# Allocation helper and shared-state object of the whole program rewritten as plain classes

A Trainium2 kernel in raw Bass, reviewed for correctness before it was run.

## The reference

~~~python
import numpy as np
import jax
import jax.numpy as jnp
def _softmax(x, axis=-1):
    return jax.nn.softmax(x, axis=axis)
def _gelu(x):
    return jax.nn.gelu(x, approximate=True)
def _silu(x):
    return jax.nn.silu(x)
def _sigmoid(x):
    return jax.nn.sigmoid(x)
def _layernorm(x, axis=-1, eps=1e-05):
    m = jnp.mean(x, axis=axis, keepdims=True)
    v = jnp.var(x, axis=axis, keepdims=True)
    return (x - m) / jnp.sqrt(v + eps)
def _scatter_add(tgt, idx, src, axis=0):
    return tgt.at[idx].add(src)
def _segment_sum(src, seg, n):
    return jax.ops.segment_sum(src, seg, n)
kernel_name = 'mk_perceiver_d1_seqx_r4_0cb857'
def setup_inputs(seed: int=0):
    np.random.seed(seed)
    _w = jnp.asarray
    def _rec_inputs():
        import jax
        import jax.numpy as jnp
        _rk = jax.random.key(seed)
        x = 7.22e-05 + 1 * jax.random.normal(jax.random.fold_in(_rk, 1), (128, 32, 256), jnp.float32)
        _lenS = 32 - jax.random.randint(jax.random.fold_in(_rk, 7), (128,), 0, max(1, 32 // 4) + 1, jnp.int32)
        _lenS2 = 257 - jax.random.randint(jax.random.fold_in(_rk, 8), (128,), 0, max(1, 257 // 4) + 1, jnp.int32)
        _ctx_1024P = jax.random.normal(jax.random.fold_in(_rk, 11), (128, 16, 256), jnp.float32)
        _ctx_1024c = jax.random.dirichlet(jax.random.fold_in(_rk, 511), 0.3 * jnp.ones((16,), jnp.float32), (128, 257))
        _ctx_1024t = jnp.einsum('bsk,bkd->bsd', _ctx_1024c, _ctx_1024P)
        _ctx_1024t = _ctx_1024t * jax.lax.rsqrt(jnp.mean(jnp.square(_ctx_1024t)) + 1e-12) * 0.953939
        ctx_1024 = 4.13588e-05 + 0.999923 * (_ctx_1024t + 0.3 * jax.random.normal(jax.random.fold_in(_rk, 611), (128, 257, 256), jnp.float32))
        return (x, ctx_1024)
    x, ctx_1024 = _rec_inputs()
    def _L0_xattn_setup():
        import jax, jax.numpy as jnp
        import numpy as np
        EMBED_DIM = 256
        B, QL, KL = (4, 512, 512)
        key = jax.random.key(seed)
        k1, k2, k3, k4 = jax.random.split(key, 4)
        hidden_states = jax.random.normal(k1, (B, QL, EMBED_DIM), dtype=jnp.float32)
        decoder_hidden_states = jax.random.normal(k2, (B, KL, EMBED_DIM), dtype=jnp.float32)
        Wq = jax.random.normal(k3, (EMBED_DIM, EMBED_DIM), dtype=jnp.float32) * (1.0 / np.sqrt(EMBED_DIM))
        Wkv = jax.random.normal(k4, (EMBED_DIM, 2 * EMBED_DIM), dtype=jnp.float32) * (1.0 / np.sqrt(EMBED_DIM))
        return {'hidden_states': hidden_states, 'decoder_hidden_states': decoder_hidden_states, 'Wq': Wq, 'Wkv': Wkv}
    _L0_xattn_all = _L0_xattn_setup()
    _L0_xattn_in = {k: v for k, v in _L0_xattn_all.items() if k in ('Wq', 'Wkv')}
    del _L0_xattn_all
    def _L0_attn_setup():
        import jax, jax.numpy as jnp
        import numpy as np
        GAMMA = 0.96875
        key = jax.random.key(seed)
        kx, kq, kk, kv = jax.random.split(key, 4)
        B, T, D = (4, 512, 256)
        x = jax.random.normal(kx, (B, T, D), dtype=jnp.float32)
        Wq = jax.random.normal(kq, (D, D), dtype=jnp.float32) * (1.0 / np.sqrt(D))
        Wk = jax.random.normal(kk, (D, D), dtype=jnp.float32) * (1.0 / np.sqrt(D))
        Wv = jax.random.normal(kv, (D, D), dtype=jnp.float32) * (1.0 / np.sqrt(D))
        return {'x': x, 'Wq': Wq, 'Wk': Wk, 'Wv': Wv}
    _L0_attn_all = _L0_attn_setup()
    _L0_attn_in = {k: v for k, v in _L0_attn_all.items() if k in ('Wq', 'Wk', 'Wv')}
    del _L0_attn_all
    def _L0_ffn_setup():
        import jax, jax.numpy as jnp
        import numpy as np
        D_MODEL = 256
        D_FF = 1024
        N_ZONES = 8
        TOP_K = 3
        ROUTER_H = 64
        BATCH = 16
        SEQ = 512
        key = jax.random.key(seed)
        ks = jax.random.split(key, 8)
        s = lambda *dims: 1.0 / np.sqrt(dims[-2] if len(dims) > 1 else dims[-1])
        x = jax.random.normal(ks[0], (BATCH, SEQ, D_MODEL), dtype=jnp.float32)
        W1 = jax.random.normal(ks[1], (D_MODEL, ROUTER_H), dtype=jnp.float32) / np.sqrt(D_MODEL)
        b1 = jnp.zeros((ROUTER_H,), dtype=jnp.float32)
        W2 = jax.random.normal(ks[2], (ROUTER_H, N_ZONES), dtype=jnp.float32) / np.sqrt(ROUTER_H)
        b2 = jnp.zeros((N_ZONES,), dtype=jnp.float32)
        Wa = jax.random.normal(ks[3], (N_ZONES, D_MODEL, D_FF), dtype=jnp.float32) / np.sqrt(D_MODEL)
        Wb = jax.random.normal(ks[4], (N_ZONES, D_FF, D_MODEL), dtype=jnp.float32) / np.sqrt(D_FF)
        return {'x': x, 'W1': W1, 'b1': b1, 'W2': W2, 'b2': b2, 'Wa': Wa, 'Wb': Wb}
    _L0_ffn_all = _L0_ffn_setup()
    _L0_ffn_in = {k: v for k, v in _L0_ffn_all.items() if k in ('W1', 'b1', 'W2', 'b2', 'Wa', 'Wb')}
    del _L0_ffn_all
    return {'x': x, 'ctx_1024': ctx_1024, 'L0_xattn_Wq': _L0_xattn_in['Wq'], 'L0_xattn_Wkv': _L0_xattn_in['Wkv'], 'L0_attn_Wq': _L0_attn_in['Wq'], 'L0_attn_Wk': _L0_attn_in['Wk'], 'L0_attn_Wv': _L0_attn_in['Wv'], 'L0_ffn_W1': _L0_ffn_in['W1'], 'L0_ffn_b1': _L0_ffn_in['b1'], 'L0_ffn_W2': _L0_ffn_in['W2'], 'L0_ffn_b2': _L0_ffn_in['b2'], 'L0_ffn_Wa': _L0_ffn_in['Wa'], 'L0_ffn_Wb': _L0_ffn_in['Wb']}
def reference(x, ctx_1024, L0_xattn_Wq, L0_xattn_Wkv, L0_attn_Wq, L0_attn_Wk, L0_attn_Wv, L0_ffn_W1, L0_ffn_b1, L0_ffn_W2, L0_ffn_b2, L0_ffn_Wa, L0_ffn_Wb):
    import jax
    import jax.numpy as jnp
    def _L0_xattn_ref(hidden_states, decoder_hidden_states, Wq, Wkv):
        import jax, jax.numpy as jnp
        import numpy as np
        EMBED_DIM = 256
        B, QL, KL = (4, 512, 512)
        d = Wq.shape[0]
        scale = 1.0 / np.sqrt(d)
        query = hidden_states @ Wq
        kv = decoder_hidden_states @ Wkv
        key, value = jnp.split(kv, 2, axis=-1)
        scores = jnp.einsum('bqd,bkd->bqk', query, key) * scale
        w = jax.nn.softmax(scores, axis=-1)
        return jnp.einsum('bqk,bkd->bqd', w, value)
    def _L0_attn_ref(x, Wq, Wk, Wv):
        import jax, jax.numpy as jnp
        import numpy as np
        GAMMA = 0.96875
        B, T, _ = x.shape
        D = Wq.shape[1]
        Q = jnp.einsum('bti,id->btd', x, Wq)
        K = jnp.einsum('bti,id->btd', x, Wk)
        V = jnp.einsum('bti,id->btd', x, Wv)
        gamma = jnp.asarray(GAMMA, x.dtype)
        m = jnp.einsum('btd,bt->td', K, V.sum(axis=-1))
        def step(s, mt):
            s_new = gamma * s + mt
            return (s_new, s_new)
        _, states = jax.lax.scan(step, jnp.zeros((D,), x.dtype), m[1:])
        S = jnp.concatenate([states[:1], states], axis=0)
        S = S.reshape(-1, T).T
        return S[None, :, :] * Q
    def _L0_ffn_ref(x, W1, b1, W2, b2, Wa, Wb):
        import jax, jax.numpy as jnp
        import numpy as np
        D_MODEL = 256
        D_FF = 1024
        N_ZONES = 8
        TOP_K = 3
        ROUTER_H = 64
        BATCH = 16
        SEQ = 512
        pooled = x.mean(axis=1)
        h = jnp.tanh(pooled @ W1 + b1)
        logits = h @ W2 + b2
        probs = jax.nn.softmax(logits, axis=-1)
        top_p, top_i = jax.lax.top_k(probs, TOP_K)
        top_w = top_p / top_p.sum(axis=-1, keepdims=True)
        onehot = jax.nn.one_hot(top_i, N_ZONES, dtype=x.dtype)
        w = jnp.einsum('bk,bke->be', top_w, onehot)
        zone_outputs = jnp.zeros_like(x)
        for e in range(N_ZONES):
            z = jax.nn.gelu(x @ Wa[e]) @ Wb[e]
            zone_outputs = zone_outputs + z * w[:, e, None, None]
        return x + zone_outputs
    x = x + _L0_xattn_ref(_layernorm(x, axis=-1), ctx_1024, L0_xattn_Wq, L0_xattn_Wkv)
    x = x + _L0_attn_ref(_layernorm(x, axis=-1), L0_attn_Wq, L0_attn_Wk, L0_attn_Wv)
    x = x + _L0_ffn_ref(_layernorm(x, axis=-1), L0_ffn_W1, L0_ffn_b1, L0_ffn_W2, L0_ffn_b2, L0_ffn_Wa, L0_ffn_Wb)
    return x
_drawn_inputs = setup_inputs
def setup_inputs(seed=0):
    import zlib
    import numpy as np
    out = dict(_drawn_inputs(seed))
    spreads = {'L0_ffn_b1': (0.0, 2.0), 'L0_ffn_b2': (0.0, 2.0)}
    factors = {'L0_ffn_W1': 23.738, 'L0_ffn_W2': 23.265, 'L0_ffn_Wa': 26.295, 'L0_ffn_Wb': 21.697}
    for name, (base, spread) in spreads.items():
        noise = np.random.default_rng([zlib.crc32(name.encode()), seed]).standard_normal(out[name].shape)
        drawn = base * np.exp(spread * noise) if base else spread * noise
        out[name] = jnp.asarray(drawn.astype(out[name].dtype))
    for name, factor in factors.items():
        out[name] = (out[name] * factor).astype(out[name].dtype)
    return out
~~~

## The kernel before

This version passed the check below.

Parts that the change does not touch are left out, as marked.

~~~python
from contextlib import ExitStack
from types import SimpleNamespace
import concourse.bass as bass
from concourse import mybir
F32 = mybir.dt.float32
I32 = mybir.dt.int32
ALU = mybir.AluOpType
ACT = mybir.ActivationFunctionType
AX = mybir.AxisListType
ds = bass.ds
P = 128
B, T, D = 128, 32, 256
KEYS = 257
DC = D // P
GB = P // T
NG = B // GB
NR = 4
EPS = 1e-5
SCALE = 1.0 / 16.0
GAMMA = 0.96875
E, TOP, HID, FF = 8, 3, 64, 1024
FC = FF // P
SLOTS = 16
TILES = (TOP * B + E * (SLOTS - 1)) // SLOTS
NSLOT = TILES * SLOTS
PAD = SLOTS * T
def wait_for(eng, sem, count):
    if isinstance(count, int) and count <= 0:
        return
    eng.wait_ge(sem, count)
def wait_alone(eng, sem, count, seen):
    if isinstance(count, int) and count <= 0:
        return
    eng.wait_ge(sem, count)
    eng.sem_inc(seen, 1)
def constants(nc, new, m):
    m.ident = new.sb("ident", [P, P])
    m.ones = new.sb("ones", [P, P])
    m.batch_mask = new.sb("batch_mask", [P, GB])
    m.time_mask = new.sb("time_mask", [P, T])
    m.minus_half = new.sb("minus_half", [P, 1])
    m.made = new.sem("made")
    m.seen, m.pool_seen = new.sem("seen"), new.sem("pool_seen")
    m.const_step = new.sem("const_step")
    n = [0]
    def build(pool):
        step = m.const_step
        def done(ins):
            n[0] += 1
            ins.then_inc(step, 1)
            pool.wait_ge(step, n[0])
        done(pool.memset(m.ident[:, :], 0.0))
        pool.affine_select(out=m.ident[:, :], in_=m.ident[:, :], compare_op=ALU.not_equal, fill=1.0,
                           base=0, pattern=[[-1, P]], channel_multiplier=1).then_inc(m.made, 1)
        pool.memset(m.ones[:, :], 1.0).then_inc(m.made, 1)
        done(pool.memset(m.minus_half[:, :], -0.5))
        done(pool.memset(m.batch_mask[:, :], 1.0))
        done(pool.affine_select(out=m.batch_mask[:, :], in_=m.batch_mask[:, :], compare_op=ALU.is_ge,
                                fill=0.0, base=0, pattern=[[-T, GB]], channel_multiplier=1))
        pool.affine_select(out=m.batch_mask[:, :], in_=m.batch_mask[:, :], compare_op=ALU.is_ge,
                           fill=0.0, base=T - 1, pattern=[[T, GB]], channel_multiplier=-1).then_inc(m.made, 1)
        done(pool.memset(m.time_mask[:, :], 0.0))
        for j in range(GB):
            last = pool.affine_select(out=m.time_mask[:, :], in_=m.time_mask[:, :], compare_op=ALU.not_equal,
                                      fill=1.0, base=-T * j, pattern=[[-1, T]], channel_multiplier=1)
            if j < GB - 1:
                done(last)
        last.then_inc(m.made, 1)
    m.build_constants = build
    m.const_steps = n
    m.all_made = 4
def attention(nc, new, m, psum, x, context, w):
    sb, sem = new.sb, new.sem
    ring = lambda name, shape, n=2: [sb(f"{name}{i}", shape) for i in range(n)]
    ident, x_all, ret_q = m.ident, m.x_all, m.ret_q
    ctx_rows = ring("ctx_rows", [P, GB, 2, D], NR)
    ctx_last = ring("ctx_last", [GB, D], NR)
    ctxT = ring("ctxT", [P, GB, DC, KEYS])
    xn = ring("xn", [P, D])
    xnT = ring("xnT_a", [P, DC, P])
    qT = ring("qT", [P, DC, P])
    probs = ring("probs", [P, KEYS])
    last_p = ring("last_p", [P, GB])
    pT = ring("pT", [P, 2, P])
    last_pT = ring("last_pT", [GB, P])
    pv = ring("pv", [P, D])
    pvT = ring("pvT", [P, DC, P])
    xn2 = ring("xn2", [P, D])
    xn2T = ring("xn2T", [P, DC, P])
    ev = ring("ev", [P, T])
    vprod, var_eps = sb("vprod", [P, D]), sb("var_eps", [P, 1])
    bn6a, bn2a, rstd_a = ring("bn6a", [P, 6]), ring("bn2a", [P, 2]), ring("rstd_a", [P, 1])
    bn6b, bn2b, rstd_b = ring("bn6b", [P, 6]), ring("bn2b", [P, 2]), ring("rstd_b", [P, 1])
    mx, nmx, rowsum, rinv, vs = (ring(n, [P, 1]) for n in ("mx", "nmx", "rowsum", "rinv", "vs"))
    x_wq, x_wkv = sb("x_wq", [P, DC, D]), sb("x_wkv", [P, DC, 2 * D])
    a_wq, a_wv = sb("a_wq", [P, DC, D]), sb("a_wv", [P, DC, D])
    w_T = ring("w_T", [P, 2, D], 3)
    qk = sb("qk", [P, DC, D])
    wv_sum = sb("wv_sum", [P, D])
    zero = sb("zero_a", [P, T])
    chunked = lambda bank, n: bank[:, 0:DC * n].rearrange("p (c n) -> p c n", c=DC)
    psC = psum[0:2]
    psT = chunked(psum[2], P)
    psX = chunked(psum[3], P)
    psS, psPV = psum[4][:, 0:KEYS], psum[4][:, 0:D]
    psP = psum[5]
    psL = psum[5][:, 3 * P:3 * P + DC * GB].rearrange("p (c b) -> p c b", c=DC)
    psY = psR = psum[6][:, 0:D]
    psU = psum[7][0:T, 0:D]
    w_in, x_first, x_rest = sem("w_in"), sem("x_first"), sem("x_rest")
    ctx_in = [sem(f"ctx_in{r}") for r in range(NR)]
    wT_done, wT_copied, w_product, w_product_copied = (
        sem(n) for n in ("wT_done", "wT_copied", "w_product", "w_product_copied"))
    seen, pool_seen = m.seen, m.pool_seen
    eps_a, eps_b = sem("eps_a"), sem("eps_b")
    st_a, ag_a, rs_a, st_b, ag_b, rs_b, mx_done, rinv_done, vs_done = (
        sem(n) for n in ("st_a", "ag_a", "rs_a", "st_b", "ag_b", "rs_b", "mx_done", "rinv_done", "vs_done"))
    xn_ready, xn_turned, xnT_ready, q_done, qT_ready = (
        sem(n) for n in ("xn_ready", "xn_turned", "xnT_ready", "q_done", "qT_ready"))
    ctx_turned = [sem(f"ctx_turned{j}") for j in range(GB)]
    ctxT_ready = [sem(f"ctxT_ready{j}") for j in range(GB)]
    last_turned, lastT_ready = sem("last_turned"), sem("lastT_ready")
    s_done, nmx_ready, p_ready, lp_ready, p_turned, pT_ready, lpT_ready = (
        sem(n) for n in ("s_done", "nmx_ready", "p_ready", "lp_ready", "p_turned", "pT_ready", "lpT_ready"))
    pv_done, pv_ready, pv_turned, pvT_ready, y_done, x2_ready = (
        sem(n) for n in ("pv_done", "pv_ready", "pv_turned", "pvT_ready", "y_done", "x2_ready"))
    xn2_ready, xn2_turned, xn2T_ready, r_done, r_copied, ev_ready, u_done = (
        sem(n) for n in ("xn2_ready", "xn2_turned", "xn2T_ready", "r_done", "r_copied", "ev_ready", "u_done"))
    m.psU = psU
    W_LOADS = 5
    X_CHUNKS = 8
    XC = NG // X_CHUNKS
    x_v = x.rearrange("(g p) d -> p g d", p=P)
    rows_v = context[:, 0:2 * P, :].rearrange("b (p c) d -> p b c d", c=2)
    last_v = context[:, 2 * P, :]
    def iterations(eng, step):
        for i in range(NR):
            step(i, i % NR, True, i >= 1, i >= 2)
        with eng.Fori(1, NG // NR) as k:
            for r in range(NR):
                step(k * NR + r, r, True, True, True)
        step(NG, 0, False, True, True)
        step(NG + 1, 1, False, False, True)
    with nc.Block() as block:
        @block.gpsimd
        def _(pool):
            m.build_constants(pool)
            pool.memset(zero[:, :], 0.0).then_inc(m.made, 1)
            def rstd_of(g, ag, rs, eps_added, bn2, rstd, ready):
                wait_for(pool, ready, g - 1)
                wait_alone(pool, ag, g + 1, pool_seen)
                pool.tensor_scalar(var_eps[:, :], bn2[:, 1:2], EPS, None, ALU.add).then_inc(eps_added, 1)
                wait_for(pool, eps_added, g + 1)
                pool.tensor_tensor(rstd[:, :], var_eps[:, :], m.minus_half[:, :], ALU.pow).then_inc(rs, 1)
            def step(i, r, front, mid, back):
                if front:
                    rstd_of(i, ag_a, rs_a, eps_a, bn2a[r % 2], rstd_a[r % 2], xn_ready)
                if back:
                    rstd_of(i - 2, ag_b, rs_b, eps_b, bn2b[r % 2], rstd_b[r % 2], xn2_ready)
            iterations(pool, step)
        @block.sync
        def _(sp):
            sp.dma_start(x_all[:, 0:XC * D].rearrange("p (g d) -> p g d", d=D), x_v[:, 0:XC, :]).then_inc(x_first, 16)
            for t, v in ((x_wq, w["x_wq"]), (x_wkv, w["x_wkv"]), (a_wv, w["a_wv"]), (a_wq, w["a_wq"]), (m.a_wk, w["a_wk"])):
                sp.dma_start(t[:, :, :], v.rearrange("(c p) n -> p c n", p=P)).then_inc(w_in, 16)
            def load(g, r):
                wait_for(sp, pv_done, g - (NR - 1))
                sp.dma_start(ctx_rows[r][:, :, :, :], rows_v[:, ds(g * GB, GB), :, :]).then_inc(ctx_in[r], 16)
                sp.dma_start(ctx_last[r][:, :], last_v[ds(g * GB, GB), :]).then_inc(ctx_in[r], 16)
            for g in range(NR):
                load(g, g)
            for j in range(1, X_CHUNKS):
                sp.dma_start(x_all[:, j * XC * D:(j + 1) * XC * D].rearrange("p (g d) -> p g d", d=D),
                             x_v[:, j * XC:(j + 1) * XC, :]).then_inc(x_rest, 16)
            with sp.Fori(1, NG // NR) as k:
                for r in range(NR):
                    load(k * NR + r, r)
        @block.tensor
        def _(pe):
            pe.wait_ge(m.made, m.all_made)
            pe.wait_ge(w_in, 16 * W_LOADS)
            for i, src in enumerate((x_wq, x_wkv, a_wv)):
                for kc in range(2):
                    for dc in range(DC):
                        o = kc * D + dc * P
                        last = pe.transpose(psum[i][:, o:o + P], src[:, dc, kc * P:kc * P + P], ident[:, :])
                last.then_inc(wT_done, 1)
            pe.wait_ge(wT_copied, 3)
            for dc in range(DC):
                for kc in range(2):
                    last = pe.matmul(psum[3][:, dc * D:(dc + 1) * D], w_T[0][:, kc, dc * P:(dc + 1) * P],
                                     w_T[1][:, kc, :], start=(kc == 0), stop=(kc == 1))
            last.then_inc(w_product, 1)
            for kc in range(2):
                last = pe.matmul(psum[4][:, 0:D], m.ones[:, :], w_T[2][:, kc, :], start=(kc == 0), stop=(kc == 1))
            last.then_inc(w_product, 1)
            pe.wait_ge(m.made, m.all_made + 1)
            pe.wait_ge(w_product_copied, 2)
            pe.matmul(psU, zero[:, :], wv_sum[:, :], start=True, stop=False, skip_group_check=True)
            def turn_context(g, r, p, js):
                for j in js:
                    if j == 0:
# ... lines 203 to 293 left out
        def _(act):
            copy = lambda o, i: act.activation(o, i, ACT.Copy)
            for i in range(3):
                act.wait_ge(wT_done, i + 1)
# ... lines 298 to 433 left out
def retention(nc, new, m, psum, kept):
    sb, sem = new.sb, new.sem
    C = 4
    NCH = NG // C
    W = C * D
# ... lines 439 to 451 left out
    SPANS = [1, 2, 4, 8, 16]
    STEPS = len(SPANS) + 2
# ... lines 454 to 462 left out
    copied = [sem(f"r_copied{j}") for j in range(2)]
    kept_v = kept.rearrange("(g p) d -> p g d", p=P)
    with nc.Block() as block:
        @block.sync
# ... lines 467 to 597 left out
def is_in(i, first, last):
    return not isinstance(i, int) or first <= i <= last
def router(nc, new, m, psum, w1, b1, w2, b2):
    sb, sem = new.sb, new.sem
    w1_sb, w2_sb = sb("w1_sb", [P, DC, HID]), sb("w2_sb", [HID, E])
    b1_sb, b2_sb = sb("b1_sb", [HID, 1]), sb("b2_sb", [1, E])
# ... lines 604 to 610 left out
    full = sb("full", [P, E])
    small = lambda name: sb(name, [P, E])
    mx, nmx, total, inv = (sb(n, [P, 1]) for n in ("r_mx", "r_nmx", "r_total", "r_inv"))
    ex, probs, rank, picked, share, weight = (small("r_" + n) for n in ("ex", "probs", "rank", "picked", "share", "weight"))
# ... lines 615 to 631 left out
    with nc.Block() as block:
        @block.sync
        def _(sp):
            sp.dma_start(w1_sb[:, :, :], w1.rearrange("(c p) n -> p c n", p=P)).then_inc(loaded, 16)
            sp.dma_start(w2_sb[:, :], w2).then_inc(loaded, 16)
            sp.dma_start(b1_sb[:, :], b1.rearrange("(n a) -> n a", a=1)).then_inc(loaded, 16)
            sp.dma_start(b2_sb[:, :], b2.rearrange("(a n) -> a n", a=1)).then_inc(loaded, 16)
        @block.gpsimd
        def _(pool):
# ... lines 641 to 649 left out
            done(pool.affine_select(out=lower[:, :, :], in_=lower[:, :, :], compare_op=ALU.is_ge, fill=0.0, base=-1,
                                    pattern=[[1, E], [-1, E]], channel_multiplier=0))
            whole = dict(allow_small_or_imprecise_dtypes=True)
            pool.iota(slot_no[:, :], pattern=[[1, NSLOT]], base=0, channel_multiplier=0, **whole)
            pool.iota(tile_no[:, :], pattern=[[SLOTS, TILES]], base=0, channel_multiplier=0, **whole)
            pool.iota(pad_col[:, :].rearrange("p (i s) -> p i s", s=SLOTS), pattern=[[0, TILES], [T, SLOTS]],
                      base=B * T + 1, channel_multiplier=0, **whole)
            pool.iota(batch_col[:, :], pattern=[[0, 1]], base=1, channel_multiplier=T, **whole)
            done(pool.iota(full[:, :], pattern=[[SLOTS, E]], base=0, channel_multiplier=0, **whole))
            pool.sem_inc(made, 1)
        @block.tensor
# ... lines 661 to 691 left out
        def _(dve):
            n = [0]
            def done(ins):
                n[0] += 1
                ins.then_inc(v, 1)
                dve.wait_ge(v, n[0])
            by_j = lambda t: t[:, :].unsqueeze(1).to_broadcast([P, E, E])
            by_e = lambda t: t[:, :].unsqueeze(2).to_broadcast([P, E, E])
            dve.wait_ge(lg_done, 1)
            done(dve.reduce_max(mx[:, :], psLg, AX.X))
# ... lines 702 to 747 left out
def experts(nc, new, m, psum, wa, wb):
    sb, sem = new.sb, new.sem
    R = mybir.dt.float32r
    N = SLOTS * T
    raw_a, raw_b = sb("raw_a", [P, DC, FF]), sb("raw_b", [P, FC, D])
    pair = lambda name, shape, n: [[sb(f"{name}{h}{i}", shape, R) for h in ("hi", "lo")] for i in range(n)]
    wa_s, wb_s = pair("wa_", [P, DC, FF], 2), pair("wb_", [P, FC, D], 2)
    cols = sb("cols", [P, DC, N])
# ... lines 756 to 760 left out
    TERMS = ((0, 0), (0, 1), (1, 0))
# ... lines 762 to 764 left out
        [sem(f"e_{n}{c}") for c in range(FC)] for n in ("up_done", "gelu_done", "h_lo", "down_done"))
    h_hi = [sem(f"e_h_hi{c}") for c in range(2)]
    def run(eng, step):
        for i in range(-1, 2):
            step(i, i % 2)
        pairs = (TILES - 1) // 2
        with eng.Fori(1, pairs) as k:
            for r in range(2):
                step(k * 2 + r, r)
        for i in range(2 * pairs, TILES + 1):
            step(i, i % 2)
    def registers(eng_type, tile):
        _, v = nc.values_load_multi_w_load_instructions(
            m.slot_col[0:1, ds(tile * SLOTS, SLOTS)], engines=[eng_type], min_val=0, max_val=B * T + PAD - T)
        return v
    with nc.Block() as block:
        @block.sync
        def _(sp):
            def load(i):
                wait_for(sp, w_lo, 2 * i)
                wait_for(sp, w_hi, 2 * i)
                e = sp.value_load(m.tile_expert[0:1, ds(i, 1)], min_val=0, max_val=E - 1)
                sp.dma_start(raw_a[:, :, :], wa[ds(e, 1), :, :].rearrange("e (c p) f -> p (e c) f", p=P)) \
                    .then_inc(w_in, 16)
                sp.dma_start(raw_b[:, :, :], wb[ds(e, 1), :, :].rearrange("e (c p) d -> p (e c) d", p=P)) \
                    .then_inc(w_in, 16)
            load(0)
            with sp.Fori(1, TILES) as i:
                load(i)
        @block.gpsimd
        def _(pool):
            pool.memset(m.acc[:, :, :], 0.0).then_inc(acc_zero, 1)
            def step(i, r):
                if is_in(i, -1, TILES - 2):
                    t, q = i + 1, 1 - r
                    v = registers(mybir.EngineType.Pool, t)
                    wait_for(pool, x_hi, t)
                    wait_for(pool, x_lo, t)
                    for j in range(SLOTS):
                        last = pool.tensor_copy(cols[:, :, j * T:(j + 1) * T], m.xnT[:, :, ds(v[j], T)])
                    last.then_inc(cols_ready, 1)
                    wait_for(pool, down_done[FC - 1], t - 1)
                    wait_for(pool, w_hi, 2 * t + 1)
                    pool.tensor_tensor(wa_s[q][1][:, :, :], raw_a[:, :, :], wa_s[q][0][:, :, :].bitcast(F32),
                                       ALU.subtract).then_inc(w_lo, 1)
                    wait_for(pool, w_hi, 2 * t + 2)
                    pool.tensor_tensor(wb_s[q][1][:, :, :], raw_b[:, :, :], wb_s[q][0][:, :, :].bitcast(F32),
                                       ALU.subtract).then_inc(w_lo, 1)
            run(pool, step)
        @block.scalar
        def _(act):
            def ready(t, q, part):
                if part == 0:
                    wait_for(act, w_in, 32 * t + 32)
                    wait_for(act, down_done[FC - 1], t - 1)
                for k, (dst, src) in enumerate(((wa_s[q][0], raw_a), (wb_s[q][0], raw_b))):
                    for half in range(2):
                        if part == 2 * k + half:
                            n = src.shape[1] // 2
                            last = act.activation(dst[:, half * n:(half + 1) * n, :], src[:, half * n:(half + 1) * n, :],
                                                  ACT.Copy)
                            if half == 1:
                                last.then_inc(w_hi, 1)
                if part == 4:
                    wait_for(act, cols_ready, t + 1)
                    act.activation(x_s[q][0][:, :, :], cols[:, :, :], ACT.Copy).then_inc(x_hi, 1)
            def step(i, r):
                for fc in range(FC):
                    if is_in(i, 0, TILES - 1):
                        wait_for(act, up_done[fc], i + 1)
                        wait_for(act, h_lo[(fc - 2) % FC], i + 1 if fc >= 2 else i)
                        act.activation(act_out[fc % 2][:, :], psH[fc % 4][:, :], ACT.Gelu_apprx_tanh) \
                            .then_inc(gelu_done[fc], 1)
                    if is_in(i, -1, TILES - 2) and 2 <= fc:
                        ready(i + 1, 1 - r, fc - 2)
            run(act, step)
        @block.vector
        def _(dve):
            def combine(i, r, v, js):
                for j in js:
                    for dc in range(DC):
                        last = dve.scalar_tensor_tensor(
                            out=m.acc[:, dc, ds(v[j], T)], in0=psZ[r][dc][:, j * T:(j + 1) * T],
                            scalar=m.slot_w[:, ds(i * SLOTS + j, 1)], in1=m.acc[:, dc, ds(v[j], T)],
                            op0=ALU.mult, op1=ALU.add)
                return last
            def step(i, r):
                v = None
                for fc in range(FC):
                    if is_in(i, 0, TILES - 1):
                        g = act_out[fc % 2]
                        hi, lo = h_s[fc % 4]
                        wait_for(dve, gelu_done[fc], i + 1)
                        wait_for(dve, down_done[(fc - 4) % FC], i + 1 if fc >= 4 else i)
                        dve.tensor_copy(hi[:, :], g[:, :]).then_inc(h_hi[fc % 2], 1)
                        wait_for(dve, h_hi[fc % 2], i * (FC // 2) + fc // 2 + 1)
                        dve.tensor_tensor(lo[:, :], g[:, :], hi[:, :].bitcast(F32), ALU.subtract).then_inc(h_lo[fc], 1)
                    if is_in(i, 1, TILES) and fc == 2:
                        v = registers(mybir.EngineType.DVE, i - 1)
                        if isinstance(i, int) and i == 1:
                            dve.wait_ge(acc_zero, 1)
                        wait_for(dve, down_done[FC - 1], i)
                        wait_for(dve, added, i - 1)
                    if is_in(i, 1, TILES) and 3 <= fc < 7:
                        q = SLOTS // 4
                        last = combine(i - 1, 1 - r, v, range((fc - 3) * q, (fc - 2) * q))
                        if fc == 6:
                            last.then_inc(added, 1)
                    if is_in(i, -1, TILES - 2) and fc == 7:
                        q = 1 - r
                        wait_for(dve, x_hi, i + 2)
                        dve.tensor_tensor(x_s[q][1][:, :, :], cols[:, :, :], x_s[q][0][:, :, :].bitcast(F32),
                                          ALU.subtract).then_inc(x_lo, 1)
            run(dve, step)
        @block.tensor
        def _(pe):
            def up(i, r, fc):
                if fc == 0:
                    wait_for(pe, x_hi, i + 1)
                    wait_for(pe, x_lo, i + 1)
                    wait_for(pe, w_hi, 2 * i + 2)
                    wait_for(pe, w_lo, 2 * i + 2)
                wait_for(pe, gelu_done[(fc - 4) % FC], i + 1 if fc >= 4 else i)
                n = 0
                for dc in range(DC):
                    for a, b in TERMS:
                        last = pe.matmul(psH[fc % 4][:, :], wa_s[r][a][:, dc, fc * P:(fc + 1) * P], x_s[r][b][:, dc, :],
                                         start=(n == 0), stop=(n == 2 * len(TERMS) - 1))
                        n += 1
                last.then_inc(up_done[fc], 1)
            def down(i, r, fc):
                wait_for(pe, h_lo[fc], i + 1)
                if fc == 0:
                    wait_for(pe, added, i - 1)
                for dc in range(DC):
                    for n, (a, b) in enumerate(TERMS):
                        last = pe.matmul(psZ[r][dc][:, :], wb_s[r][a][:, fc, dc * P:(dc + 1) * P], h_s[fc % 4][b][:, :],
                                         start=(fc == 0 and n == 0), stop=(fc == FC - 1 and n == len(TERMS) - 1))
                last.then_inc(down_done[fc], 1)
            def step(i, r):
                for fc in range(FC):
                    if is_in(i, 0, TILES - 1):
                        up(i, r, fc)
                        if fc >= 2:
                            down(i, r, fc - 2)
                    if is_in(i, 1, TILES) and fc < 2:
                        down(i - 1, 1 - r, FC - 2 + fc)
            run(pe, step)
def finish(nc, new, m, psum, kept, out):
    sb, sem = new.sb, new.sem
    G, BUF = 2, 4
    STEPS = NG // G
    base = [sb(f"base{i}", [P, G * D]) for i in range(BUF)]
    res = [sb(f"res{i}", [P, G * D]) for i in range(BUF)]
    loaded = [sem(f"f_loaded{i}") for i in range(BUF)]
    stored = [sem(f"f_stored{i}") for i in range(BUF)]
    turned, added = sem("f_turned"), sem("f_added")
    kept_v = kept.rearrange("(g p) d -> p g d", p=P)
    out_v = out.rearrange("(g p) d -> p g d", p=P)
    split = lambda t: t[:, :].rearrange("p (g d) -> p g d", d=D)
    def rounds(eng, step):
        for r in range(BUF):
            step(r, r)
        with eng.Fori(1, STEPS // BUF) as k:
            for r in range(BUF):
                step(k * BUF + r, r)
    with nc.Block() as block:
        @block.sync
        def _(sp):
            def step(i, r):
                wait_for(sp, added, i - (BUF - 1))
                sp.dma_start(split(base[r]), kept_v[:, ds(i * G, G), :]).then_inc(loaded[r], 16)
            rounds(sp, step)
        @block.tensor
        def _(pe):
            for i in range(STEPS):
                if i >= BUF:
                    pe.wait_ge(added, i - (BUF - 1))
                for g in range(G):
                    for dc in range(DC):
                        o = g * D + dc * P
                        last = pe.transpose(psum[i % BUF][:, o:o + P],
                                            m.acc[:, dc, (i * G + g) * P:(i * G + g + 1) * P], m.ident[:, :])
                last.then_inc(turned, 1)
        @block.vector
        def _(dve):
            def step(i, r):
                wait_for(dve, loaded[r], (i - r) * (16 // BUF) + 16)
                wait_for(dve, stored[r], (i - r) * (16 // BUF))
                wait_for(dve, turned, i + 1)
                dve.tensor_tensor(res[r][:, :], psum[r][:, :], base[r][:, :], ALU.add).then_inc(added, 1)
            rounds(dve, step)
        @block.scalar
        def _(act):
            def step(i, r):
                wait_for(act, added, i + 1)
                act.dma_start(out_v[:, ds(i * G, G), :], split(res[r])).then_inc(stored[r], 16)
            rounds(act, step)
            for r in range(BUF):
                act.wait_ge(stored[r], 16 * (STEPS // BUF))
def room(nc, stack, sems):
    return SimpleNamespace(
        sb=lambda name, shape, dt=F32: stack.enter_context(nc.sbuf_tensor(name, shape, dt)),
        sem=lambda name: sems.enter_context(nc.semaphore(name)))
def program(nc, x, context, x_wq, x_wkv, a_wq, a_wk, a_wv, w1, b1, w2, b2, wa, wb, out):
    m = SimpleNamespace()
    kept = nc.dram_tensor("kept", [B * T, D], F32, kind="Internal").ap()
    with ExitStack() as whole:
        new = room(nc, whole, whole)
        psum = [whole.enter_context(nc.psum_tensor(f"bank{i}", [P, 512], F32)) for i in range(8)]
        constants(nc, new, m)
        m.xnT = new.sb("xnT", [P, DC, B * T + PAD])
        with ExitStack() as rows:
            held = room(nc, rows, whole)
            m.x_all, m.ret_q = held.sb("x_all", [P, NG * D]), held.sb("ret_q", [P, NG * D])
            m.a_wk = held.sb("a_wk", [P, DC, D])
            with ExitStack() as own:
                attention(nc, room(nc, own, whole), m, psum, x.rearrange("b t d -> (b t) d"), context,
                          dict(x_wq=x_wq, x_wkv=x_wkv, a_wq=a_wq, a_wk=a_wk, a_wv=a_wv))
            with ExitStack() as own:
                retention(nc, room(nc, own, whole), m, psum, kept)
        m.tile_expert = new.sb("tile_expert", [1, TILES], I32)
        m.slot_col = new.sb("slot_col", [1, NSLOT], I32)
        m.slot_w = new.sb("slot_w", [P, NSLOT])
        m.acc = new.sb("acc", [P, DC, B * T + PAD])
        with ExitStack() as own:
            router(nc, room(nc, own, whole), m, psum, w1, b1, w2, b2)
        with ExitStack() as own:
            experts(nc, room(nc, own, whole), m, psum, wa, wb)
        with ExitStack() as own:
            finish(nc, room(nc, own, whole), m, psum, kept, out.rearrange("b t d -> (b t) d"))
_INS = ["x", "ctx_1024", "L0_xattn_Wq", "L0_xattn_Wkv", "L0_attn_Wq", "L0_attn_Wk", "L0_attn_Wv", "L0_ffn_W1",
        "L0_ffn_b1", "L0_ffn_W2", "L0_ffn_b2", "L0_ffn_Wa", "L0_ffn_Wb"]
_OUTS = [((128, 32, 256), "float32")]
def kernel(**inputs):
    import numpy as _np
    import concourse.bacc as _bacc
    from concourse import mybir as _mybir
    from concourse.bass_utils import run_bass_kernel_spmd as _run
    nc = _bacc.Bacc("TRN2", target_bir_lowering=False, num_devices=1)
    arrays, args = {}, []
    for name in _INS:
        a = _np.ascontiguousarray(inputs[name])
        arrays[f"in_{name}_dram"] = a
        args.append(nc.dram_tensor(f"in_{name}_dram", a.shape, _mybir.dt.from_np(a.dtype), kind="ExternalInput").ap())
    for i, (shape, dtype) in enumerate(_OUTS):
        dt = _mybir.dt.from_np(_np.dtype(dtype))
        args.append(nc.dram_tensor(f"out_{i}_dram", shape, dt, kind="ExternalOutput").ap())
    program(nc, *args)
    r = _run(nc, [arrays], core_ids=[0])
    return r.results[0]["out_0_dram"]
~~~

## The change

The change drops the import of `SimpleNamespace` and replaces its two uses with small classes. `Room` carries the builder and two exit stacks, and offers `sb` and `sem` as methods that allocate SBUF tensors and semaphores. `Shared` is an empty object that holds what one phase leaves for the next. The five phases and the instructions they emit are meant to stay as they were.

~~~diff
--- before.py
+++ after.py
@@ -1,6 +1,5 @@
 from contextlib import ExitStack
-from types import SimpleNamespace
 import concourse.bass as bass
 from concourse import mybir
 F32 = mybir.dt.float32
 I32 = mybir.dt.int32
@@ -961,39 +960,44 @@
                 act.dma_start(out_v[:, ds(i * G, G), :], split(res[r])).then_inc(stored[r], 16)
             rounds(act, step)
             for r in range(BUF):
                 act.wait_ge(stored[r], 16 * (STEPS // BUF))
-def room(nc, stack, sems):
-    return SimpleNamespace(
-        sb=lambda name, shape, dt=F32: stack.enter_context(nc.sbuf_tensor(name, shape, dt)),
-        sem=lambda name: sems.enter_context(nc.semaphore(name)))
+class Room:
+    def __init__(self, nc, stack, sems):
+        self.nc, self.stack, self.sems = nc, stack, sems
+    def sb(self, name, shape, dt=F32):
+        return self.stack.enter_context(self.nc.sbuf_tensor(name, shape, dt))
+    def sem(self, name):
+        return self.sems.enter_context(self.nc.semaphore(name))
+class Shared:
+    pass
 def program(nc, x, context, x_wq, x_wkv, a_wq, a_wk, a_wv, w1, b1, w2, b2, wa, wb, out):
-    m = SimpleNamespace()
+    m = Shared()
     kept = nc.dram_tensor("kept", [B * T, D], F32, kind="Internal").ap()
     with ExitStack() as whole:
-        new = room(nc, whole, whole)
+        new = Room(nc, whole, whole)
         psum = [whole.enter_context(nc.psum_tensor(f"bank{i}", [P, 512], F32)) for i in range(8)]
         constants(nc, new, m)
         m.xnT = new.sb("xnT", [P, DC, B * T + PAD])
         with ExitStack() as rows:
-            held = room(nc, rows, whole)
+            held = Room(nc, rows, whole)
             m.x_all, m.ret_q = held.sb("x_all", [P, NG * D]), held.sb("ret_q", [P, NG * D])
             m.a_wk = held.sb("a_wk", [P, DC, D])
             with ExitStack() as own:
-                attention(nc, room(nc, own, whole), m, psum, x.rearrange("b t d -> (b t) d"), context,
+                attention(nc, Room(nc, own, whole), m, psum, x.rearrange("b t d -> (b t) d"), context,
                           dict(x_wq=x_wq, x_wkv=x_wkv, a_wq=a_wq, a_wk=a_wk, a_wv=a_wv))
             with ExitStack() as own:
-                retention(nc, room(nc, own, whole), m, psum, kept)
+                retention(nc, Room(nc, own, whole), m, psum, kept)
         m.tile_expert = new.sb("tile_expert", [1, TILES], I32)
         m.slot_col = new.sb("slot_col", [1, NSLOT], I32)
         m.slot_w = new.sb("slot_w", [P, NSLOT])
         m.acc = new.sb("acc", [P, DC, B * T + PAD])
         with ExitStack() as own:
-            router(nc, room(nc, own, whole), m, psum, w1, b1, w2, b2)
+            router(nc, Room(nc, own, whole), m, psum, w1, b1, w2, b2)
         with ExitStack() as own:
-            experts(nc, room(nc, own, whole), m, psum, wa, wb)
+            experts(nc, Room(nc, own, whole), m, psum, wa, wb)
         with ExitStack() as own:
-            finish(nc, room(nc, own, whole), m, psum, kept, out.rearrange("b t d -> (b t) d"))
+            finish(nc, Room(nc, own, whole), m, psum, kept, out.rearrange("b t d -> (b t) d"))
 _INS = ["x", "ctx_1024", "L0_xattn_Wq", "L0_xattn_Wkv", "L0_attn_Wq", "L0_attn_Wk", "L0_attn_Wv", "L0_ffn_W1",
         "L0_ffn_b1", "L0_ffn_W2", "L0_ffn_b2", "L0_ffn_Wa", "L0_ffn_Wb"]
 _OUTS = [((128, 32, 256), "float32")]
 def kernel(**inputs):
~~~

## The check

The check is the build for the chip, then a run in the instruction-level simulator with its race detector on. The run must end, and the outputs must be finite and agree with the reference within bounds. The ways it can end:

A. it passes
B. a data race: two accesses to the same memory (SBUF, PSUM or DRAM) that nothing orders, a PSUM bank conflict among them
C. a semaphore race: a wait that different increments can meet, or an increment or clear that is not ordered with a wait and can change what the wait sees
D. deadlock or hang: instructions wait on each other for ever, whether the build finds the cycle, the simulator stops, or the run times out
E. NaN or inf turns up in an output or on the way
F. wrong values: finite, but they differ from the reference by more than the check allows
G. a read of memory that was never written or still holds another tile's data, or an access out of bounds
H. the build refuses the kernel: no space, an operand or instruction that the hardware rules do not allow, or a check of the builder such as low-precision accumulation
I. the chip stops the program with an error

## The review, before the run

The diff touches only host-side Python that runs while the kernel is built. The question is whether the builder receives the same calls, in the same order and with the same lifetimes. If so, addresses, semaphore numbers and instruction streams match the version that passed.

**Stacks and lifetimes.** This would be the dangerous slip. `room(nc, stack, sems)` put tensors on `stack` and semaphores on `sems`. `Room.__init__(self, nc, stack, sems)` keeps that order, `sb` enters `self.stack`, and `sem` enters `self.sems`. Every phase still passes `Room(nc, own, whole)`. SBUF is therefore released when a phase ends, while semaphores live to the end. With the two swapped, SBUF would overflow and the semaphores of a phase would be released at its end; they are not swapped.

**Space.** `x_all` and `ret_q` take 32 KiB per partition each and sit in `held = Room(nc, rows, whole)`. That stack closes before `m.acc` (2 × 4608 × 4 B = 36 KiB) is allocated. In `experts` the residents are:
- `xnT` at 36 KiB and `acc` at 36 KiB,
- `raw_a` and `raw_b` at 16 KiB together,
- the hi/lo weight pairs at 64 KiB,
- `cols` at 4 KiB, plus smaller tiles.

This is the same as before. The eight PSUM banks are still entered directly on `whole`, in the same place.

**Call signatures.** The phases do `sb, sem = new.sb, new.sem`. On a `Room` these are bound methods, so `sb("x_wq", [P, DC, D])` reaches `self` correctly. The third positional argument in `sb(f"{name}{h}{i}", shape, R)` still lands in `dt`. The default `dt=F32` is evaluated in the class body, after `F32` is defined at the top of the file. `held.sb("a_wk", [P, DC, D])` works the same way.

**Callable stored on the shared object.** `m.build_constants = build` is an instance attribute, so Python does not bind it. `m.build_constants(pool)` still passes `pool` as the only argument. It would have gained a `self` had it been set on the class. `m` is created once by `m = Shared()`, and attributes such as `m.made`, `m.psU` and `m.const_steps` are set on that instance.

**Leftover names.** All seven former `room(...)` calls are now `Room(...)`: `new`, `held`, `attention`, `retention`, `router`, `experts` and `finish`. In the visible text `SimpleNamespace` occurred only in `room` and `program`, and both are rewritten. The folded bodies of `attention`, `retention` and `router` cannot be read. A third use there would raise `NameError` during the build. This is the place that deserves the least trust, though those bodies visibly work through `sb`, `sem` and `m`.

**Synchronisation, spot-checked although unchanged.**
- `experts`: TILES = 504 // 16 = 31 and `pairs` = 15. The loop covers tiles 2 to 29 and the tail covers 30 and 31, so `TILES` itself gets its combine step.
- `h_hi[fc % 2]` gains 4 per tile, which matches `i * (FC // 2) + fc // 2 + 1`.
- `finish`: `loaded[r]` is awaited at `(i - r) * (16 // BUF) + 16`, giving 16, 32, 48, 64 over four uses. The final `stored[r]` wait is 16 × 4 = 64, which equals the four stores per buffer.
- `finish`: a PSUM bank is reused only after `pe.wait_ge(added, i - (BUF - 1))`.

**Numerics and initialisation.** No operand, dtype or instruction changes, so values and written bytes are those of the earlier version.

Chances: A 0.965, B 0.004, C 0.004, D 0.003, E 0.002, F 0.005, G 0.003, H 0.013, I 0.001.

Forecast: A

## The result

The version passed the check.

## Why

The version passes because the change alters only how Python reaches the allocation calls and which kind of object keeps the shared handles. The visible code gives the builder the same requests, with the same lifetimes, as the version that passed before.

**Which stack gets what.** `room(nc, stack, sems)` entered tensors on `stack` and semaphores on `sems`. `Room.__init__` stores the three arguments in the same order, `sb` enters `self.stack`, and `sem` enters `self.sems`. A phase receives `Room(nc, own, whole)`, so its SBUF goes when `own` closes and its semaphores stay until `whole` closes.

Exchanging the two attributes would have been a small slip with a large effect. `x_all` and `ret_q` (64 KiB per partition) would then still be held in `experts`. There `xnT` and `acc` take 36 KiB each, and the raw weights, weight pairs and `cols` take 84 KiB. That is already 220 KiB before the attention tiles are added, and the Trainium skill's page "SBUF — State Buffer" gives about 208 KiB usable. The semaphores of a phase would also have been handed back at its end. What value a later owner would find in them is not shown. This slip was not run.

**When the stacks close.** The `with ExitStack()` blocks in `program` keep their nesting. `rows` still closes before `m.acc = new.sb("acc", [P, DC, B * T + PAD])`. Creating `held` on `whole` instead would have kept 66 KiB per partition (`x_all`, `ret_q` and the 2 KiB of `m.a_wk`) alive into the expert phase (not run).

**Methods in place of lambdas.** The phases take `sb, sem = new.sb, new.sem`. On an instance these are bound methods, so `sb("x_wq", [P, DC, D])` fills `name` and `shape`. The third argument of `sb(f"{name}{h}{i}", shape, R)` still fills `dt`, so the hi/lo weight tiles stay float32r. A missing `self` would have shifted every argument by one and stopped the build (not run).

**A function kept on the shared object.** `m.build_constants = build` sets an attribute of the instance made by `m = Shared()`, and Python does not bind it. `m.build_constants(pool)` therefore still passes `pool` alone. Set on the class and called through an instance, `build` would have received two arguments (not run).

**Names.** All seven calls of `room` became `Room`, and both printed uses of `SimpleNamespace` went with its import. `program` calls each of the five phases once, unconditionally, so a stale name met anywhere on the build path would have raised an error. The pass shows that none was met in the lines left out.

The engine programs in the printed text are outside the diff. Their waits, such as `wait_for(dve, stored[r], (i - r) * (16 // BUF))`, keep the ordering that the earlier pass had exercised.

The evidence does not include a comparison of the two instruction streams. Their identity is read from the source; both runs passing agrees with it but does not prove it.

## On a chip

No chip run of either version is shown. By the code, the change emits the same instructions, so it should neither add nor remove a risk on the chip. Whatever the simulator pass of the earlier version left open there is still open.

## The review in hindsight

The forecast was right. The deciding step was to treat the change as a question about calls and lifetimes: "the builder receives the same calls, in the same order and with the same lifetimes". The review then closed four ways in which this rewrite could have gone wrong: argument order, bound methods, the position of `dt`, and the unbound `m.build_constants`.

It also named the right place for least trust, a leftover `SimpleNamespace` in lines it could not read, and gave H the largest chance after A. The passing build closed that doubt.

The claim that swapped stacks would overflow SBUF was stated without a sum. The review's own sizes bear it out: 64 KiB for `x_all` and `ret_q` on top of 72 KiB for `xnT` and `acc` and 84 KiB of expert tiles.

## What to carry to other kernels

When allocation helpers are rewritten, check first which stack each kind of resource enters and when that stack closes, since SBUF space and the life of semaphores depend on it. Then check argument positions, the binding of functions stored on objects, and every use of a removed name. If the calls that reach the builder, their order and the lifetimes are all unchanged, the new version has the ordering and numerics of the earlier one, any fault that its check missed included.
